# A change to a kernel

A Trainium2 kernel in Tile for eight cores. Each change is traced through the code before it is run; then its result is given, and at the end why.

## The inputs

From the reference program:

~~~python
kernel_name = 'mk_prb_d1_jaxref_r8_7db5b9'
~~~

The reference program's inputs, by name, type and shape, before any split over the cores:

~~~text
L0_attn_hidden_states: bfloat16 [16, 256, 256]
L0_attn_w_dkv: bfloat16 [128, 256]
L0_attn_w_q: bfloat16 [256, 256]
L0_attn_w_uk: bfloat16 [256, 128]
L0_attn_w_uv: bfloat16 [256, 128]
L0_attn_w_o: bfloat16 [256, 256]
L0_ffn_gate_w: bfloat16 [16, 256]
L0_ffn_expert_gate_up: bfloat16 [16, 352, 256]
L0_ffn_expert_down: bfloat16 [16, 256, 176]
L0_ffn_shared_gate_up: bfloat16 [1408, 256]
L0_ffn_shared_down: bfloat16 [256, 704]
L0_ffn_shared_gate_vec: bfloat16 [1, 256]
~~~

## The kernel

This version passes the check below. Lines that stand in the diff are not repeated here, as marked.

~~~python
from concourse import mybir
import concourse.bass as bass
BF = mybir.dt.bfloat16
F32 = mybir.dt.float32
# ... lines 5 to 10 stand in the diff
    return {
        "L0_attn_hidden_states": (SHARD, None, None),
        "L0_ffn_expert_gate_up": (SHARD, None, None),
        "L0_ffn_expert_down": (SHARD, None, None),
        "L0_ffn_shared_down": (None, SHARD),
    }
def kernel(tc, ins, outs):
    nc = tc.nc
    out = outs[0]
    x_d = ins["L0_attn_hidden_states"]
    egu_d = ins["L0_ffn_expert_gate_up"]
    ed_d = ins["L0_ffn_expert_down"]
    sgu_d = ins["L0_ffn_shared_gate_up"]
    sd_d = ins["L0_ffn_shared_down"]
    with (
        tc.tile_pool(name="sb", bufs=1) as sb,
        tc.tile_pool(name="work", bufs=3) as work,
        tc.tile_pool(name="ps", bufs=1, space=bass.MemoryType.PSUM) as psp,
        tc.tile_pool(name="dr", bufs=1, space=bass.MemoryType.DRAM) as drp,
    ):
        cnt = [0]
        def ps(bank, shape, dtype=F32):
            cnt[0] += 1
            return psp.tile(shape, dtype, offset=bank * 2048, name=f"ps{cnt[0]}", tag=f"ps{cnt[0]}")
        def mm(o, l, r, start, stop=True):
            nc.tensor.matmul(o, l, r, start=start, stop=stop, skip_group_check=True)
        pid = nc.sync.partition_id()
        rot = [0]
        def nb():
            rot[0] += 1
            return (rot[0] - 1) % 8
        x_sb = sb.tile([128, 4, 256], BF, name="x_sb")
        nat = [sb.tile([128, 2, 256], BF, name=f"nat{c}") for c in range(4)]
        nd = sb.tile([128, 2, 440], BF, name="nd")
        wdkv = sb.tile([128, 256], BF, name="wdkv")
        wq = sb.tile([128, 2, 256], BF, name="wq")
        wuk = sb.tile([128, 2, 128], BF, name="wuk")
        wuv = sb.tile([128, 2, 128], BF, name="wuv")
        wo = sb.tile([128, 2, 256], BF, name="wo")
        gw = sb.tile([17, 256], BF, name="gw")
        egu = egu_d.rearrange("e (u i) h -> e i u h", u=2)
        sgu = sgu_d.rearrange("(u i) h -> i u h", u=2)
        nc.sync.dma_start(out=x_sb[:], in_=x_d.rearrange("b (q p) h -> p (b q) h", p=128))
# ... lines 54 to 85 stand in the diff
        wkT = sb.tile([128, 4, 4, 32], BF, name="wkT")
        nc.vector.memset(wkT[:], 0.0)
        posi = sb.tile([128, 256], F32, name="posi")
        nc.gpsimd.iota(posi[:], pattern=[[1, 256]], base=0, channel_multiplier=0,
                       allow_small_or_imprecise_dtypes=True)
        mhalf = sb.tile([128, 4], F32, name="mhalf")
        nc.vector.memset(mhalf[:], -0.5)
        ones = sb.tile([128, 128], BF, name="ones")
        nc.vector.memset(ones[:], 1.0)
# ... lines 95 to 106 stand in the diff
        for t in range(4):
            nc.vector.bn_stats(st[:, t, :], x_sb[:, t, :])
        for t in range(4):
            nc.vector.bn_aggr(mv[:, t, :], st[:, t, :])
        ve = sb.tile([128, 4], F32, name="ve")
        nc.vector.tensor_scalar(ve[:], mv[:, :, 1], 1e-5, None, op0=OP.add)
# ... lines 113 to 169 stand in the diff
            t0 = s * 256
            ev = cwd[0:16:2, t0:t0 + 256]
            od = cwd[1:16:2, t0:t0 + 256]
            sh = cwd[16:17, t0:t0 + 256].to_broadcast([8, 256])
            if c == 0:
                return eng.dma_start(out=W[s][0][:], in_=ev.partition_broadcast(128))
            if c == 1:
                eng.dma_start(out=W[s][1][0:48], in_=ev.partition_broadcast(48))
                return eng.dma_start(out=W[s][1][48:128], in_=od.partition_broadcast(80))
            if c == 2:
                eng.dma_start(out=W[s][2][0:96], in_=od.partition_broadcast(96))
                return eng.dma_start(out=W[s][2][96:128], in_=sh.partition_broadcast(32))
            return eng.dma_start(out=W3[s][:], in_=cwd[16, t0:t0 + 256].partition_broadcast(112))
# ... lines 183 to 191 stand in the diff
                    nc.tensor.transpose(t[:, o:o + n], nat[c][0:n, gu, kc * 128:(kc + 1) * 128], ident[0:n, 0:n])
            o0 = 4 * n
            for hc in range(2):
                nc.tensor.transpose(t[0:n, o0 + hc * 128:o0 + hc * 128 + 128],
                                    nd[:, hc, c * 128:c * 128 + n], ident[:])
            if c < 3:
                nc.scalar.copy(mine[c][:], t[:, 0:768])
# ... lines 199 to 361 stand in the diff
            mm(acc[s][:, tt, :], l, r, not started[s], True)
            started[s] = True
        def wo_step(s):
            for tt in range(2):
# ... lines 366 to 380 stand in the diff
                    if c < 3:
# ... lines 382 to 442 stand in the diff
~~~

## The check

Each version is built for the chip and then run in the instruction-level simulator with its race detector on. The run must end, and the outputs must be finite and agree with the reference within bounds. A version can fail by a data race, a semaphore race, a deadlock, NaN or inf, wrong values, a read of memory that it has not written, or a refusal by the build. The simulator fills memory that was never written with NaN and refuses most reads of bytes that still belong to an earlier tile. Tile gives a tile its slot at its first write; tiles of one tag take their slots in the order in which the code first writes them, while other ready work may be reordered; a deadlock over slots is found when the kernel is built.

## Change 1, to the kernel above

~~~diff
--- before.py
+++ after.py
@@ -5,6 +5,7 @@
 ACTF = mybir.ActivationFunctionType
 OP = mybir.AluOpType
 AX = mybir.AxisListType
+NEG = -1e30
 SHARD = ("core_a", "core_b", "hbm")
 GROUPS = [list(range(8))]
 def input_shard_spec():
@@ -54,32 +55,29 @@
         nc.scalar.dma_start(out=gw[0:16], in_=ins["L0_ffn_gate_w"][:, :])
         nc.scalar.dma_start(out=gw[16:17], in_=ins["L0_ffn_shared_gate_vec"][:, :])
         nc.sync.dma_start(out=nat[0][:], in_=egu[0, 0:128])
-        nc.scalar.dma_start(
-            out=nd[:, 0, 0:352].rearrange("p (e i) -> p e i", e=2),
-            in_=ed_d[:, 0:128, :].rearrange("e p i -> p e i"),
-        )
-        nc.sync.dma_start(
-            out=nd[:, 1, 0:352].rearrange("p (e i) -> p e i", e=2),
-            in_=ed_d[:, 128:256, :].rearrange("e p i -> p e i"),
-        )
+        for hc, eng in ((0, nc.scalar), (1, nc.sync)):
+            eng.dma_start(
+                out=nd[:, hc, 0:352].rearrange("p (e i) -> p e i", e=2),
+                in_=ed_d[:, hc * 128:(hc + 1) * 128, :].rearrange("e p i -> p e i"),
+            )
+        nc.sync.dma_start(out=nat[1][48:128], in_=egu[1, 0:80])
+        nc.sync.dma_start(out=nat[1][0:48], in_=egu[0, 128:176])
         nc.gpsimd.dma_start(out=wdkv[:], in_=ins["L0_attn_w_dkv"][:, :])
-        nc.sync.dma_start(out=wq[:], in_=ins["L0_attn_w_q"].rearrange("(c p) h -> p c h", p=128))
+        nc.gpsimd.dma_start(out=wq[:], in_=ins["L0_attn_w_q"].rearrange("(c p) h -> p c h", p=128))
         nc.sync.dma_start(out=wuk[:], in_=ins["L0_attn_w_uk"].rearrange("(c p) h -> p c h", p=128))
-        nc.sync.dma_start(out=nat[1][0:48], in_=egu[0, 128:176])
-        nc.sync.dma_start(out=nat[1][48:128], in_=egu[1, 0:80])
-        nc.sync.dma_start(out=wuv[:], in_=ins["L0_attn_w_uv"].rearrange("(c p) h -> p c h", p=128))
+        nc.sync.dma_start(out=nat[2][96:128], in_=sgu[bass.ds(pid * 88, 32)])
         nc.sync.dma_start(out=nat[2][0:96], in_=egu[1, 80:176])
-        nc.sync.dma_start(out=nat[2][96:128], in_=sgu[bass.ds(pid * 88, 32)])
         nc.sync.dma_start(out=nd[:, :, 352:440], in_=sd_d.rearrange("(c p) i -> p c i", p=128))
         nc.sync.dma_start(out=nat[3][0:56], in_=sgu[bass.ds(pid * 88 + 32, 56)])
-        nc.sync.dma_start(out=wo[:], in_=ins["L0_attn_w_o"].rearrange("(c p) h -> p c h", p=128))
+        nc.gpsimd.dma_start(out=wuv[:], in_=ins["L0_attn_w_uv"].rearrange("(c p) h -> p c h", p=128))
+        nc.gpsimd.dma_start(out=wo[:], in_=ins["L0_attn_w_o"].rearrange("(c p) h -> p c h", p=128))
         ident = sb.tile([128, 128], BF, name="ident")
         nc.vector.memset(ident[:], 0.0)
         nc.gpsimd.affine_select(out=ident[:], in_=ident[:], compare_op=OP.not_equal, fill=1.0,
                                 base=0, pattern=[[-1, 128]], channel_multiplier=1)
         mask4 = sb.tile([128, 4, 128], BF, name="mask4")
         nc.vector.memset(mask4[:], 0.0)
-        nc.gpsimd.affine_select(out=mask4[:], in_=mask4[:], compare_op=OP.is_ge, fill=-1e30,
+        nc.gpsimd.affine_select(out=mask4[:], in_=mask4[:], compare_op=OP.is_ge, fill=NEG,
                                 base=0, pattern=[[0, 4], [-1, 128]], channel_multiplier=1)
         wqT = sb.tile([128, 2, 4, 4, 32], BF, name="wqT")
         nc.vector.memset(wqT[:], 0.0)
@@ -95,12 +93,19 @@
         mine = [sb.tile([128, 768], BF, name=f"mine{c}") for c in range(3)]
         mine.append(sb.tile([128, 480], BF, name="mine3"))
         nc.vector.memset(mine[3][:], 0.0)
-        sel = sb.tile([128, 2], F32, name="sel")
-        nc.vector.tensor_reduce(sel[:], ident[:].rearrange("p (r c) -> p c r", r=4)[:, 16:18, :], axis=AX.X, op=OP.add)
+        E = sb.tile([128, 32], F32, name="E")
+        nc.vector.tensor_reduce(E[:], ident[:].rearrange("p (r c) -> p c r", r=4), axis=AX.X, op=OP.add)
+        qb = sb.tile([128, 8], F32, name="qb")
+        nc.vector.tensor_scalar(qb[:], E[:, 18:26], E[:, 16:17], None, op0=OP.add)
+        vb = sb.tile([128, 8], F32, name="vb")
+        nc.vector.memset(vb[:], 0.0)
+        for i in range(1, 8):
+            nc.vector.tensor_scalar(vb[:, i:], E[:, 17 + i:18 + i].to_broadcast([128, 8 - i]), vb[:, i:i + 1], None, op0=OP.add)
         vaug = sb.tile([128, 4, 16, 17], BF, name="vaug")
         nc.vector.memset(vaug[:, :, :, 16], 1.0)
         ka = sb.tile([128, 256], F32, name="ka")
         maskT4 = sb.tile([128, 4, 128], BF, name="maskT4")
+        nc.vector.memset(maskT4[:], 0.0)
         mx = [sb.tile([128, 4, 128], BF, name=f"mx{t}") for t in range(4)]
         st = sb.tile([128, 4, 6], F32, name="st")
         mv = sb.tile([128, 4, 2], F32, name="mv")
@@ -113,57 +118,65 @@
         rstd = sb.tile([128, 4], F32, name="rstd")
         nc.gpsimd.tensor_tensor(rstd[:], ve[:], mhalf[:], op=OP.pow)
         gT = sb.tile([128, 2, 17], BF, name="gT")
-        tg = ps(nb(), [128, 2, 18], BF)
-        for kc in range(2):
-            nc.tensor.transpose(tg[:, kc, 0:17], gw[:, kc * 128:(kc + 1) * 128], ident[0:17, 0:17])
-        nc.vector.tensor_copy(gT[:], tg[:, :, 0:17])
         xT = sb.tile([128, 2, 512], BF, name="xT")
-        t_ = ps(nb(), [128, 2, 512], BF)
-        for t in range(4):
-            for kc in range(2):
-                nc.tensor.transpose(t_[:, kc, t * 128:(t + 1) * 128], x_sb[:, t, kc * 128:(kc + 1) * 128], ident[:])
-        nc.scalar.copy(xT[:], t_[:])
-        S_ps = ps(nb(), [128, 17])
-        for kc in range(2):
-            mm(S_ps[:], ones[:], gT[:, kc, :], kc == 0)
-        L_ps = ps(nb(), [128, 4, 17])
-        for t in range(4):
-            for kc in range(2):
-                mm(L_ps[:, t, :], xT[:, kc, t * 128:(t + 1) * 128], gT[:, kc, :], kc == 0)
+        S_ps = ps(6, [128, 17])
+        L_ps = ps(7, [128, 4, 17])
+        def raw_transposes():
+            for kc in range(2):
+                t_ = ps(kc, [128, 512], BF)
+                for t in range(4):
+                    nc.tensor.transpose(t_[:, t * 128:(t + 1) * 128], x_sb[:, t, kc * 128:(kc + 1) * 128], ident[:])
+                if kc == 0:
+                    nc.scalar.copy(xT[:, kc], t_[:])
+                else:
+                    nc.vector.tensor_copy(xT[:, kc], t_[:])
+            tg = ps(5, [128, 2, 18], BF)
+            for kc in range(2):
+                nc.tensor.transpose(tg[:, kc, 0:17], gw[:, kc * 128:(kc + 1) * 128], ident[0:17, 0:17])
+            nc.vector.tensor_copy(gT[:], tg[:, :, 0:17])
+        def logits():
+            for kc in range(2):
+                mm(S_ps[:], ones[:], gT[:, kc, :], kc == 0)
+            for t in range(4):
+                for kc in range(2):
+                    mm(L_ps[:, t, :], xT[:, kc, t * 128:(t + 1) * 128], gT[:, kc, :], kc == 0)
         xn = sb.tile([128, 4, 256], BF, name="xn")
         for t in range(4):
             nc.vector.tensor_scalar(xn[:, t, :], x_sb[:, t, :], mv[:, t, 0:1], rstd[:, t:t + 1],
                                     op0=OP.subtract, op1=OP.mult)
-        sm_ = sb.tile([128, 4, 17], F32, name="sm_")
-        nc.vector.tensor_tensor(sm_[:], mv[:, :, 0:1].to_broadcast([128, 4, 17]),
-                                S_ps[:].unsqueeze(1).to_broadcast([128, 4, 17]), op=OP.mult)
-        lg = sb.tile([128, 4, 17], F32, name="lg")
-        nc.vector.tensor_tensor(lg[:], L_ps[:], sm_[:], op=OP.subtract)
-        nc.vector.tensor_tensor(lg[:], lg[:], rstd[:].unsqueeze(2).to_broadcast([128, 4, 17]), op=OP.mult)
-        sg = sb.tile([128, 4], F32, name="sg")
-        nc.scalar.activation(sg[:], lg[:, :, 16], ACTF.Tanh, scale=0.5)
-        top = sb.tile([128, 4, 8], F32, name="top")
-        for t in range(4):
-            nc.vector.max(top[:, t, :], lg[:, t, 0:16])
-        ex = sb.tile([128, 4, 16], F32, name="ex")
-        nc.vector.tensor_tensor(ex[:], lg[:, :, 0:16], top[:, :, 0:1].to_broadcast([128, 4, 16]), op=OP.subtract)
-        nc.scalar.activation(ex[:], ex[:], ACTF.Exp)
-        msk = sb.tile([128, 4, 16], F32, name="msk")
-        nc.vector.tensor_tensor(msk[:], lg[:, :, 0:16], top[:, :, 3:4].to_broadcast([128, 4, 16]), op=OP.is_ge)
-        cw = sb.tile([128, 4, 17], BF, name="cw")
-        nc.vector.tensor_scalar(cw[:, :, 16], sg[:], 0.5, 0.5, op0=OP.mult, op1=OP.add)
-        nc.vector.tensor_tensor(ex[:], ex[:], msk[:], op=OP.mult)
-        sm = sb.tile([128, 4], F32, name="sm")
-        nc.vector.tensor_reduce(sm[:], ex[:], axis=AX.X, op=OP.add)
-        nc.vector.reciprocal(sm[:], sm[:])
-        nc.vector.tensor_tensor(cw[:, :, 0:16], ex[:], sm[:].unsqueeze(2).to_broadcast([128, 4, 16]), op=OP.mult)
-        cwT_ps = ps(nb(), [17, 512], BF)
-        for t in range(4):
-            nc.tensor.transpose(cwT_ps[:, t * 128:(t + 1) * 128], cw[:, t, :], ident[:])
-        cwT = sb.tile([17, 512], BF, name="cwT")
-        nc.vector.tensor_copy(cwT[:], cwT_ps[:])
+        def router():
+            sm_ = sb.tile([128, 4, 17], F32, name="sm_")
+            nc.vector.tensor_tensor(sm_[:], mv[:, :, 0:1].to_broadcast([128, 4, 17]),
+                                    S_ps[:].unsqueeze(1).to_broadcast([128, 4, 17]), op=OP.mult)
+            lg = sb.tile([128, 4, 17], F32, name="lg")
+            nc.vector.tensor_tensor(lg[:], L_ps[:], sm_[:], op=OP.subtract)
+            nc.vector.tensor_tensor(lg[:], lg[:], rstd[:].unsqueeze(2).to_broadcast([128, 4, 17]), op=OP.mult)
+            sg = sb.tile([128, 4], F32, name="sg")
+            nc.scalar.activation(sg[:], lg[:, :, 16], ACTF.Tanh, scale=0.5)
+            top = sb.tile([128, 4, 8], F32, name="top")
+            for t in range(4):
+                nc.vector.max(top[:, t, :], lg[:, t, 0:16])
+            ex = sb.tile([128, 4, 16], F32, name="ex")
+            nc.vector.tensor_tensor(ex[:], lg[:, :, 0:16], top[:, :, 0:1].to_broadcast([128, 4, 16]), op=OP.subtract)
+            nc.scalar.activation(ex[:], ex[:], ACTF.Exp)
+            msk = sb.tile([128, 4, 16], F32, name="msk")
+            nc.vector.tensor_tensor(msk[:], lg[:, :, 0:16], top[:, :, 3:4].to_broadcast([128, 4, 16]), op=OP.is_ge)
+            cw = sb.tile([128, 4, 17], BF, name="cw")
+            nc.vector.tensor_scalar(cw[:, :, 16], sg[:], 0.5, 0.5, op0=OP.mult, op1=OP.add)
+            nc.vector.tensor_tensor(ex[:], ex[:], msk[:], op=OP.mult)
+            sm = sb.tile([128, 4], F32, name="sm")
+            nc.vector.tensor_reduce(sm[:], ex[:], axis=AX.X, op=OP.add)
+            nc.vector.reciprocal(sm[:], sm[:])
+            nc.vector.tensor_tensor(cw[:, :, 0:16], ex[:], sm[:].unsqueeze(2).to_broadcast([128, 4, 16]), op=OP.mult)
+            return cw
+        def router_out(cw):
+            cwT_ps = ps(6, [17, 512], BF)
+            for t in range(4):
+                nc.tensor.transpose(cwT_ps[:, t * 128:(t + 1) * 128], cw[:, t, :], ident[:])
+            cwT = sb.tile([17, 512], BF, name="cwT")
+            nc.vector.tensor_copy(cwT[:], cwT_ps[:])
+            nc.sync.dma_start(out=cwd[:], in_=cwT[:])
         cwd = drp.tile([17, 512], BF, name="cwd")
-        nc.sync.dma_start(out=cwd[:], in_=cwT[:])
         W = [[sb.tile([128, 8, 256], BF, name=f"W{s}{c}") for c in range(3)] for s in range(2)]
         W3 = [sb.tile([112, 256], BF, name=f"W3{s}") for s in range(2)]
         def load_w(eng, s, c):
@@ -183,9 +196,9 @@
         every = [sb.tile([128, 8, 768], BF, name=f"every{c}") for c in range(3)]
         every.append(sb.tile([128, 8, 480], BF, name="every3"))
         ROWS = [128, 128, 128, 56]
-        def prep(c):
+        def prep(c, bank):
             n = ROWS[c]
-            t = ps(nb(), [128, 1024], BF)
+            t = ps(bank, [128, 1024], BF)
             for kc in range(2):
                 for gu in range(2):
                     o = (kc * 2 + gu) * n
@@ -199,163 +212,180 @@
             else:
                 nc.scalar.copy(mine[c][:, 0:224], t[:, 0:224])
                 nc.scalar.copy(mine[c][0:56, 224:480], t[0:56, 224:480])
-        prep(0)
+        xnT = sb.tile([128, 2, 512], BF, name="xnT")
+        wdkvT = sb.tile([128, 2, 128], BF, name="wdkvT")
+        ckvT = sb.tile([128, 512], BF, name="ckvT")
+        qT = sb.tile([128, 4, 512], BF, name="qT")
+        kT = sb.tile([128, 4, 512], BF, name="kT")
+        woT = sb.tile([128, 2, 256], BF, name="woT")
+        wvT = sb.tile([128, 256], BF, name="wvT")
+        def attn_weights():
+            t_ = ps(4, [128, 2, 128], BF)
+            for kc in range(2):
+                nc.tensor.transpose(t_[:, kc, :], wdkv[:, kc * 128:(kc + 1) * 128], ident[:])
+            nc.vector.tensor_copy(wdkvT[:], t_[:])
+            t_ = ps(5, [128, 2, 16, 16], BF)
+            for kc in range(2):
+                for c in range(2):
+                    nc.tensor.transpose(t_[:, kc, c * 8:(c + 1) * 8, :], wq[:, c, kc * 128:(kc + 1) * 128], ident[:])
+            for kc in range(2):
+                nc.scalar.mul(wqT[:, kc, :, :, 0:16], t_[:, kc].rearrange("p (g r) d -> p g r d", g=4), 0.25)
+            t_ = ps(4, [128, 16, 16], BF)
+            for c in range(2):
+                nc.tensor.transpose(t_[:, c * 8:(c + 1) * 8, :], wuk[:, c, :], ident[:])
+            nc.vector.tensor_copy(wkT[:, :, :, 0:16], t_[:].rearrange("p (g r) d -> p g r d", g=4))
+        def xn_transposes():
+            for kc in range(2):
+                t_ = ps(2 + kc, [128, 512], BF)
+                for t in range(4):
+                    nc.tensor.transpose(t_[:, t * 128:(t + 1) * 128], xn[:, t, kc * 128:(kc + 1) * 128], ident[:])
+                if kc == 0:
+                    nc.scalar.copy(xnT[:, kc], t_[:])
+                else:
+                    nc.vector.tensor_copy(xnT[:, kc], t_[:])
+        def proj_ckv():
+            t_ = ps(6, [128, 512])
+            for kc in range(2):
+                mm(t_[:], wdkvT[:, kc, :], xnT[:, kc, :], kc == 0)
+            nc.scalar.copy(ckvT[:], t_[:])
+        def proj_q(gp, bank):
+            t_ = ps(bank, [128, 2, 512])
+            for i in range(2):
+                for kc in range(2):
+                    mm(t_[:, i, :], wqT[:, kc, 2 * gp + i].rearrange("p r d -> p (r d)"), xnT[:, kc, :], kc == 0)
+            src = t_[:].rearrange("p g (s b j) -> p g s b j", s=2, b=8)
+            dst = qT[:, 2 * gp:2 * gp + 2, :].rearrange("p g (s b j) -> p g s b j", s=2, b=8)
+            for i in range(8):
+                nc.scalar.activation(dst[:, :, :, i, :], src[:, :, :, i, :], ACTF.Identity, bias=qb[:, i:i + 1])
+        def proj_k(g, bank):
+            t_ = ps(bank, [128, 2, 256])
+            mm(t_[:].rearrange("p a b -> p (a b)"), wkT[:, g].rearrange("p r d -> p (r d)"), ckvT[:], True)
+            nc.vector.tensor_tensor(kT[:, g, :].rearrange("p (a b) -> p a b", a=2), t_[:],
+                                    ka[:].unsqueeze(1).to_broadcast([128, 2, 256]), op=OP.add)
+        def proj_v(banks):
+            t_ = ps(banks[0], [128, 256], BF)
+            for c in range(2):
+                nc.tensor.transpose(t_[:, c * 128:(c + 1) * 128], wuv[:, c, :], ident[:])
+            nc.scalar.copy(wvT[:], t_[:])
+            for t in range(4):
+                t_ = ps(banks[1 + t % 2], [128, 256])
+                mm(t_[:], ckvT[:, t * 128:(t + 1) * 128], wvT[:], True)
+                nc.scalar.copy(vaug[:, t, :, 0:16], t_[:].rearrange("p (h d) -> p h d", h=16))
+        def proj_o(bank):
+            t_ = ps(bank, [128, 2, 256], BF)
+            for c in range(2):
+                for kc in range(2):
+                    nc.tensor.transpose(t_[:, kc, c * 128:(c + 1) * 128], wo[:, c, kc * 128:(kc + 1) * 128], ident[:])
+            nc.scalar.copy(woT[:], t_[:])
+        nc.gpsimd.affine_select(out=maskT4[:], in_=maskT4[:], compare_op=OP.is_ge, fill=NEG,
+                                base=0, pattern=[[0, 4], [1, 128]], channel_multiplier=-1)
+        nc.vector.tensor_scalar(ka[:], posi[:], 0.0625, E[:, 16:17], op0=OP.mult, op1=OP.mult)
+        nc.vector.tensor_scalar(ka[:], ka[:], E[:, 17:18], None, op0=OP.add)
+        nc.vector.scalar_tensor_tensor(ka[:].rearrange("p (b j) -> p b j", b=8), vb[:].unsqueeze(2).to_broadcast([128, 8, 32]),
+                                       NEG, ka[:].rearrange("p (b j) -> p b j", b=8), op0=OP.mult, op1=OP.add)
+        with tc.manual_schedule(engines={mybir.EngineType.PE}):
+            raw_transposes()
+            prep(0, 4)
+            logits()
+            prep(1, 3)
+            xn_transposes()
+            attn_weights()
+            proj_ckv()
+            proj_q(0, 0)
+        cw = router()
+        with tc.manual_schedule(engines={mybir.EngineType.PE}):
+            router_out(cw)
+            proj_q(1, 2)
+            prep(2, 7)
+            for g in range(4):
+                proj_k(g, 4 + g % 2)
+            prep(3, 6)
         with tc.collective(replica_groups=GROUPS, shared_outs=[e[:] for e in every], sems=4) as cc:
             def bc(c):
                 cc.remote_dma_broadcast_einops(every[c][:], mine[c][:], remote_sem=cc.sems[c],
                                                repeat="R p f -> S p R f")
             bc(0)
+            bc(1)
             last = load_w(nc.gpsimd, 0, 0)
-            for c in range(1, 4):
-                prep(c)
-                with tc.issue_after(last.ins):
-                    bc(c)
-                    last = load_w(nc.gpsimd, 0, c)
+            with tc.issue_after(last.ins):
+                bc(2)
+                last = load_w(nc.gpsimd, 0, 1)
+            with tc.issue_after(last.ins):
+                bc(3)
+                last = load_w(nc.gpsimd, 0, 2)
+            load_w(nc.gpsimd, 0, 3)
             for c in range(4):
                 cc.wait_inc(cc.sems[c], 16, acquire=[every[c][:]])
         gu3 = sb.tile([128, 4, 8, 56], BF, name="gu3")
         wd3 = sb.tile([112, 4, 256], BF, name="wd3")
-        xnT = sb.tile([128, 2, 512], BF, name="xnT")
-        t_ = ps(nb(), [128, 2, 512], BF)
-        for t in range(4):
-            for kc in range(2):
-                nc.tensor.transpose(t_[:, kc, t * 128:(t + 1) * 128], xn[:, t, kc * 128:(kc + 1) * 128], ident[:])
-        nc.vector.tensor_copy(xnT[:], t_[:])
-        wdkvT = sb.tile([128, 2, 128], BF, name="wdkvT")
-        t_ = ps(nb(), [128, 2, 128], BF)
-        for kc in range(2):
-            nc.tensor.transpose(t_[:, kc, :], wdkv[:, kc * 128:(kc + 1) * 128], ident[:])
-        nc.vector.tensor_copy(wdkvT[:], t_[:])
-        t_ = ps(nb(), [128, 2, 16, 16], BF)
-        for kc in range(2):
-            for c in range(2):
-                nc.tensor.transpose(t_[:, kc, c * 8:(c + 1) * 8, :], wq[:, c, kc * 128:(kc + 1) * 128], ident[:])
-        for kc in range(2):
-            nc.scalar.mul(wqT[:, kc, :, :, 0:16], t_[:, kc].rearrange("p (g r) d -> p g r d", g=4), 0.25)
-        t_ = ps(nb(), [128, 16, 16], BF)
-        for c in range(2):
-            nc.tensor.transpose(t_[:, c * 8:(c + 1) * 8, :], wuk[:, c, :], ident[:])
-        nc.vector.tensor_copy(wkT[:, :, :, 0:16], t_[:].rearrange("p (g r) d -> p g r d", g=4))
-        nc.vector.tensor_scalar(ka[:], posi[:], 0.0625, None, op0=OP.mult)
-        nc.vector.tensor_scalar(ka[:], ka[:], sel[:, 0:1], sel[:, 1:2], op0=OP.mult, op1=OP.add)
         for t in range(4):
             nc.gpsimd.memset(mx[t][:], 0.0)
-        nc.gpsimd.memset(maskT4[:], 0.0)
-        nc.gpsimd.affine_select(out=maskT4[:], in_=maskT4[:], compare_op=OP.is_ge, fill=-1e30,
-                                base=0, pattern=[[0, 4], [1, 128]], channel_multiplier=-1)
-        ckvT = sb.tile([128, 512], BF, name="ckvT")
-        t_ = ps(nb(), [128, 512])
-        for kc in range(2):
-            mm(t_[:], wdkvT[:, kc, :], xnT[:, kc, :], kc == 0)
-        nc.scalar.copy(ckvT[:], t_[:])
-        qT = sb.tile([128, 4, 512], BF, name="qT")
-        kT = sb.tile([128, 4, 512], BF, name="kT")
-        for g in range(4):
-            t_ = ps(nb(), [128, 512])
-            for kc in range(2):
-                mm(t_[:], wqT[:, kc, g].rearrange("p r d -> p (r d)"), xnT[:, kc, :], kc == 0)
-            nc.scalar.activation(qT[:, g, :], t_[:], ACTF.Identity, bias=sel[:, 0:1])
-            t_ = ps(nb(), [128, 2, 256])
-            mm(t_[:].rearrange("p a b -> p (a b)"), wkT[:, g].rearrange("p r d -> p (r d)"), ckvT[:], True)
-            nc.vector.tensor_tensor(kT[:, g, :].rearrange("p (a b) -> p a b", a=2), t_[:],
-                                    ka[:].unsqueeze(1).to_broadcast([128, 2, 256]), op=OP.add)
         pT = [[work.tile([128, 4, 4, 128], BF, name=f"pT{b}", tag=f"pT{b}", bufs=1) for b in range(3)] for s in range(2)]
         attnT = sb.tile([128, 2, 512], BF, name="attnT")
-        woT = sb.tile([128, 2, 256], BF, name="woT")
-        wvT = sb.tile([128, 256], BF, name="wvT")
-        def late_weights():
-            t_ = ps(nb(), [128, 256], BF)
-            for c in range(2):
-                nc.tensor.transpose(t_[:, c * 128:(c + 1) * 128], wuv[:, c, :], ident[:])
-            nc.scalar.copy(wvT[:], t_[:])
-            for t in range(4):
-                t_ = ps(nb(), [128, 256])
-                mm(t_[:], ckvT[:, t * 128:(t + 1) * 128], wvT[:], True)
-                nc.scalar.copy(vaug[:, t, :, 0:16], t_[:].rearrange("p (h d) -> p h d", h=16))
-            t_ = ps(nb(), [128, 2, 256], BF)
-            for c in range(2):
-                for kc in range(2):
-                    nc.tensor.transpose(t_[:, kc, c * 128:(c + 1) * 128], wo[:, c, kc * 128:(kc + 1) * 128], ident[:])
-            nc.scalar.copy(woT[:], t_[:])
-        def scores(bank, s, qt, kt, rp, transposed):
-            sc = ps(bank, [128, 2, 4, 128])
+        blocks = [(0, 0), (1, 0), (1, 1)]
+        flip = [0]
+        gub = [[4, 5]]
+        def gbank():
+            flip[0] += 1
+            return gub[0][flip[0] % len(gub[0])]
+        def scores(s, b, transposed):
+            qt, kt = blocks[b]
+            sc = ps(0, [128, 4, 4, 128])
             q0 = s * 256 + qt * 128
             k0 = s * 256 + kt * 128
-            diag = qt == kt
-            if diag:
-                for i in range(2):
-                    mm(sc[:, i], ident[:], (maskT4 if transposed else mask4)[:], True, False)
             for g in range(4):
-                for i in range(2):
-                    r = 2 * rp + i
+                for r in range(4):
                     p = slice(32 * r, 32 * r + 32)
                     if transposed:
-                        mm(sc[:, i, g, :], kT[p, g, k0:k0 + 128], qT[p, g, q0:q0 + 128], not diag)
+                        mm(sc[:, r, g, :], kT[p, g, k0:k0 + 128], qT[p, g, q0:q0 + 128], g == 0)
                     else:
-                        mm(sc[:, i, g, :], qT[p, g, q0:q0 + 128], kT[p, g, k0:k0 + 128], not diag)
+                        mm(sc[:, r, g, :], qT[p, g, q0:q0 + 128], kT[p, g, k0:k0 + 128], g == 0)
+            if qt == kt:
+                m = maskT4 if transposed else mask4
+                for t in range(4):
+                    for a in range(4):
+                        p = slice(32 * a, 32 * a + 32)
+                        mm(sc[:, (a + t) % 4, :, p], ident[p, :], m[p, :, p], False)
             return sc
-        blocks = [(0, 0), (1, 0), (1, 1)]
-        def mk_attn(s, banks):
-            nm = [sb.tile([128, 4, 4], F32, name=f"nm{s}{b}") for b in range(3)]
-            bi = [0]
-            def bank():
-                bi[0] += 1
-                return banks[(bi[0] - 1) % len(banks)]
-            def mxv(t):
-                return mx[t][:].rearrange("p g (r d) -> p r g d", r=4)[:, :, :, 17]
-            def p1(b, rp):
-                qt, kt = blocks[b]
-                sc = scores(bank(), s, qt, kt, rp, False)
-                nc.vector.tensor_reduce(nm[b][:, 2 * rp:2 * rp + 2, :], sc[:], axis=AX.X, op=OP.max, negate=True)
-                if b == 0 and rp == 1:
-                    nc.vector.tensor_copy(mxv(2 * s), nm[0][:])
-                if b == 2 and rp == 1:
-                    nc.vector.tensor_tensor(mxv(2 * s + 1), nm[1][:], nm[2][:], op=OP.min)
-            def tr(qt):
-                t_ = ps(bank(), [128, 4, 128], BF)
-                for g in range(4):
-                    nc.tensor.transpose(t_[:, g, :], mx[2 * s + qt][:, g, :], ident[:])
-                q0 = s * 256 + qt * 128
-                nc.vector.tensor_tensor(qT[:, :, q0:q0 + 128], qT[:, :, q0:q0 + 128], t_[:], op=OP.add)
-            def p2(b, rp):
-                qt, kt = blocks[b]
-                sc = scores(bank(), s, qt, kt, rp, True)
-                nc.scalar.activation(pT[s][b][:, 2 * rp:2 * rp + 2], sc[:], ACTF.Exp)
-            def pv(qt):
-                bk = bank()
-                o = ps(bk, [128, 16, 17])
-                bl = [(0, 0)] if qt == 0 else [(1, 0), (2, 1)]
-                for h in range(16):
-                    for i, (b, kt) in enumerate(bl):
-                        mm(o[:, h, :], pT[s][b][:, h % 4, h // 4, :], vaug[:, 2 * s + kt, h, :], i == 0, i == len(bl) - 1)
-                rc = work.tile([128, 16], F32, name="rc")
-                nc.vector.reciprocal(rc[:], o[:, :, 16])
-                at = work.tile([128, 16, 16], BF, name="at")
-                nc.vector.tensor_tensor(at[:], o[:, :, 0:16], rc[:].unsqueeze(2).to_broadcast([128, 16, 16]), op=OP.mult)
-                t_ = ps(bk + 1, [128, 2, 128], BF)
-                for c in range(2):
-                    nc.tensor.transpose(t_[:, c, :], at[:, c * 8:(c + 1) * 8, :].rearrange("p h d -> p (h d)"), ident[:])
-                q0 = s * 256 + qt * 128
-                nc.vector.tensor_copy(attnT[:, :, q0:q0 + 128], t_[:])
-            L = []
-            for b in range(3):
-                for rp in range(2):
-                    L.append(lambda b=b, rp=rp: p1(b, rp))
-            L.append(lambda: tr(0))
-            L.append(lambda: tr(1))
-            for b in range(3):
-                for rp in range(2):
-                    L.append(lambda b=b, rp=rp: p2(b, rp))
-            L.append(lambda: pv(0))
-            L.append(lambda: pv(1))
-            return L
-        a0 = mk_attn(0, [0, 2])
-        a1 = mk_attn(1, [0])
-        for f in a0[:6]:
-            f()
-        late_weights()
-        for f in a0[6:]:
-            f()
+        nm = [[sb.tile([128, 4, 4], F32, name=f"nm{s}{b}") for b in range(3)] for s in range(2)]
+        def mxv(t):
+            return mx[t][:].rearrange("p g (r d) -> p r g d", r=4)[:, :, :, 17]
+        def p1(s, b):
+            sc = scores(s, b, False)
+            for rp in range(2):
+                nc.vector.tensor_reduce(nm[s][b][:, 2 * rp:2 * rp + 2, :], sc[:, 2 * rp:2 * rp + 2], axis=AX.X, op=OP.max, negate=True)
+            if b == 0:
+                nc.vector.tensor_copy(mxv(2 * s), nm[s][0][:])
+            if b == 2:
+                nc.vector.tensor_tensor(mxv(2 * s + 1), nm[s][1][:], nm[s][2][:], op=OP.min)
+        def tr(s, qt):
+            t_ = ps(gbank(), [128, 4, 128], BF)
+            for g in range(4):
+                nc.tensor.transpose(t_[:, g, :], mx[2 * s + qt][:, g, :], ident[:])
+            q0 = s * 256 + qt * 128
+            nc.vector.tensor_tensor(qT[:, :, q0:q0 + 128], qT[:, :, q0:q0 + 128], t_[:], op=OP.add)
+        def p2(s, b):
+            sc = scores(s, b, True)
+            for rp in range(2):
+                nc.scalar.activation(pT[s][b][:, 2 * rp:2 * rp + 2], sc[:, 2 * rp:2 * rp + 2], ACTF.Exp)
+        def pv(s, qt):
+            bk = gbank()
+            o = ps(bk, [128, 16, 17])
+            bl = [(0, 0)] if qt == 0 else [(1, 0), (2, 1)]
+            for h in range(16):
+                for i, (b, kt) in enumerate(bl):
+                    mm(o[:, h, :], pT[s][b][:, h % 4, h // 4, :], vaug[:, 2 * s + kt, h, :], i == 0, i == len(bl) - 1)
+            rc = work.tile([128, 16], F32, name="rc")
+            nc.vector.reciprocal(rc[:], o[:, :, 16])
+            at = work.tile([128, 16, 16], BF, name="at")
+            nc.vector.tensor_tensor(at[:], o[:, :, 0:16], rc[:].unsqueeze(2).to_broadcast([128, 16, 16]), op=OP.mult)
+            return at
+        def at_out(s, qt, at):
+            t_ = ps(gbank(), [128, 2, 128], BF)
+            for c in range(2):
+                nc.tensor.transpose(t_[:, c, :], at[:, c * 8:(c + 1) * 8, :].rearrange("p h d -> p (h d)"), ident[:])
+            q0 = s * 256 + qt * 128
+            nc.vector.tensor_copy(attnT[:, :, q0:q0 + 128], t_[:])
         acc = [ps(6 + s, [128, 2, 256]) for s in range(2)]
         started = [False, False]
         def acc_mm(s, tt, l, r):
@@ -366,15 +396,16 @@
                 for c in range(2):
                     acc_mm(s, tt, attnT[:, c, s * 256 + tt * 128:s * 256 + tt * 128 + 128], woT[:, c, :])
         nc.vector.tensor_copy(gu3[:], every[3][:, :, 0:224].rearrange("p r (o i) -> p o r i", o=4))
-        nc.sync.dma_start(out=wd3[0:56], in_=every[3][0:56, 0:8:2, 224:480])
-        nc.sync.dma_start(out=wd3[56:112], in_=every[3][0:56, 1:8:2, 224:480])
-        for c in range(4):
-            load_w(nc.sync, 1, c)
-        flip = [0]
-        def moe(s, c, r, banks, tanh):
+        with tc.manual_schedule(engines={mybir.EngineType.SP}):
+            nc.sync.dma_start(out=wd3[0:56], in_=every[3][0:56, 0:8:2, 224:480])
+            nc.sync.dma_start(out=wd3[56:112], in_=every[3][0:56, 1:8:2, 224:480])
+            for c in range(4):
+                load_w(nc.sync, 1, c)
+        def moe(s, c, r, mode, tts=(0, 1)):
             n = 128 if c < 3 else 112
-            gu = ps(banks[flip[0] % len(banks)], [128, 2, 256])
-            flip[0] += 1
+            m = 128 * len(tts)
+            o0 = tts[0] * 128
+            gu = ps(gbank(), [128, 2, 256])
             for u in range(2):
                 for kc in range(2):
                     o = kc * 2 + u
@@ -382,61 +413,98 @@
                         l = every[c][:, r, o * 128:(o + 1) * 128]
                     else:
                         l = gu3[:, o, 2 * r:2 * r + 2, :].rearrange("p r i -> p (r i)")
-                    mm(gu[0:n, u, :], l, xnT[:, kc, s * 256:(s + 1) * 256], kc == 0, kc == 1)
-            w = W[s][c][:, r, :] if c < 3 else W3[s][:]
-            h = work.tile([128, 256], BF, name="h", bufs=6)
-            a = work.tile([128, 256], BF, name="a", bufs=4)
-            b = work.tile([128, 256], BF, name="b", bufs=4)
-            if tanh:
+                    mm(gu[0:n, u, 0:m], l, xnT[:, kc, s * 256 + o0:s * 256 + o0 + m], kc == 0, kc == 1)
+            w = (W[s][c][:, r, o0:o0 + m] if c < 3 else W3[s][:, o0:o0 + m])
+            h = work.tile([128, 256], BF, name="h", bufs=8)
+            a = work.tile([128, 256], BF, name="a", bufs=8)
+            b = work.tile([128, 256], BF, name="b", bufs=8)
+            h_, a_, b_ = h[0:n, 0:m], a[0:n, 0:m], b[0:n, 0:m]
+            g_, u_ = gu[0:n, 0, 0:m], gu[0:n, 1, 0:m]
+            if mode == "tanh":
                 th = work.tile([128, 256], F32, name="th", bufs=4)
-                us = work.tile([128, 256], BF, name="us", bufs=4)
-                nc.scalar.activation(th[0:n], gu[0:n, 0, :], ACTF.Tanh, scale=0.5)
-                nc.scalar.mul(us[0:n], gu[0:n, 1, :], 0.5)
-                nc.vector.scalar_tensor_tensor(a[0:n], th[0:n], 1.0, gu[0:n, 0, :], op0=OP.add, op1=OP.mult)
-                nc.gpsimd.tensor_tensor(b[0:n], us[0:n], w, op=OP.mult)
-                nc.vector.tensor_tensor(h[0:n], a[0:n], b[0:n], op=OP.mult)
+                us = work.tile([128, 256], BF, name="us", bufs=8)
+                nc.scalar.activation(th[0:n, 0:m], g_, ACTF.Tanh, scale=0.5)
+                nc.scalar.mul(us[0:n, 0:m], u_, 0.5)
+                nc.vector.scalar_tensor_tensor(a_, th[0:n, 0:m], 1.0, g_, op0=OP.add, op1=OP.mult)
+                nc.gpsimd.tensor_tensor(b_, us[0:n, 0:m], w, op=OP.mult)
+                nc.vector.tensor_tensor(h_, a_, b_, op=OP.mult)
+            elif mode == "silu2":
+                us = work.tile([128, 256], BF, name="us", bufs=8)
+                nc.scalar.activation(a_, g_, ACTF.Silu)
+                nc.scalar.copy(us[0:n, 0:m], u_)
+                nc.gpsimd.tensor_tensor(b_, us[0:n, 0:m], w, op=OP.mult)
+                nc.vector.tensor_tensor(h_, a_, b_, op=OP.mult)
             else:
-                nc.scalar.activation(a[0:n], gu[0:n, 0, :], ACTF.Silu)
-                nc.vector.tensor_tensor(b[0:n], a[0:n], gu[0:n, 1, :], op=OP.mult)
-                nc.gpsimd.tensor_tensor(h[0:n], b[0:n], w, op=OP.mult)
+                nc.scalar.activation(a_, g_, ACTF.Silu)
+                nc.vector.tensor_tensor(b_, a_, u_, op=OP.mult)
+                nc.gpsimd.tensor_tensor(h_, b_, w, op=OP.mult)
             wd = every[c][:, r, 512:768] if c < 3 else wd3[:, r, :]
             def down():
-                for tt in range(2):
-                    acc_mm(s, tt, h[0:n, tt * 128:(tt + 1) * 128], wd)
+                for i, tt in enumerate(tts):
+                    acc_mm(s, tt, h[0:n, i * 128:(i + 1) * 128], wd)
             return down
         yo = sb.tile([128, 2, 512], BF, name="yo")
         yall = [sb.tile([128, 8, 512], BF, name=f"yall{s}") for s in range(2)]
-        def finish(s):
-            nc.vector.tensor_tensor(yo[:, s, :].rearrange("p (a b) -> p a b", a=2), acc[s][:],
-                                    x_sb[:, 2 * s:2 * s + 2, :], op=OP.add)
-            with tc.collective(replica_groups=GROUPS, shared_outs=[yall[s][:]], sems=1) as cc:
-                cc.remote_dma_broadcast_einops(yall[s][:], yo[:, s, :], remote_sem=cc.sems[0],
+        def finish(s, tts=(0, 1)):
+            k = len(tts)
+            t0 = tts[0]
+            lo, hi = t0 * 256, (t0 + k) * 256
+            nc.vector.tensor_tensor(yo[:, s, lo:hi].rearrange("p (a b) -> p a b", a=k), acc[s][:, t0:t0 + k, :],
+                                    x_sb[:, 2 * s + t0:2 * s + t0 + k, :], op=OP.add)
+            ya = yall[s][:] if k == 2 else yhalf[t0][:]
+            with tc.collective(replica_groups=GROUPS, shared_outs=[ya], sems=1) as cc:
+                cc.remote_dma_broadcast_einops(ya, yo[:, s, lo:hi], remote_sem=cc.sems[0],
                                                repeat="R p f -> S p R f")
-                cc.wait_inc(cc.sems[0], 16, acquire=[yall[s][:]])
+                cc.wait_inc(cc.sems[0], 16, acquire=[ya])
             ov = out.rearrange("(r s) (t p) h -> s t p r h", s=2, p=128)
-            for tt in range(2):
-                nc.sync.dma_start(out=ov[s, tt], in_=yall[s][:, :, tt * 256:(tt + 1) * 256])
+            for i, tt in enumerate(tts):
+                nc.sync.dma_start(out=ov[s, tt], in_=ya[:, :, i * 256:(i + 1) * 256])
+        yhalf = [sb.tile([128, 8, 256], BF, name=f"yhalf{t}") for t in range(2)]
         chunks = [(c, r) for c in range(3) for r in range(8)] + [(3, j) for j in range(4)]
+        queue = [(0, c, r) for (c, r) in chunks] + [(1, c, r) for (c, r) in chunks]
         pend = []
-        LAG = 3
-        NT = 14
-        wo_step(0)
-        todo = list(a1)
-        for i, (c, r) in enumerate(chunks):
-            if todo:
-                todo.pop(0)()
-            pend.append(moe(0, c, r, [2, 3, 4, 5], i < NT))
+        LAG = 5
+        done = [0]
+        def chunk(mode):
+            s, c, r = queue[done[0]]
+            done[0] += 1
+            pend.append((s, moe(s, c, r, mode)))
             if len(pend) > LAG:
-                pend.pop(0)()
-        assert not todo
-        while pend:
-            pend.pop(0)()
-        finish(0)
-        wo_step(1)
-        for (c, r) in chunks:
-            pend.append(moe(1, c, r, [0, 1, 2, 3, 4, 5], False))
-            if len(pend) > LAG:
-                pend.pop(0)()
-        while pend:
-            pend.pop(0)()
-        finish(1)
+                pend.pop(0)[1]()
+        ats = {}
+        steps = []
+        for s in range(2):
+            for b in range(3):
+                steps.append((lambda s=s, b=b: p1(s, b), 3, "silu2"))
+            steps.append((lambda s=s: tr(s, 0), 0, "silu2"))
+            steps.append((lambda s=s: tr(s, 1), 0, "silu2"))
+            if s == 0:
+                steps.append((lambda: proj_v([4, 5, 4]), 0, "silu2"))
+                steps.append((lambda: proj_o(5), 0, "silu2"))
+        def do_pv(s, qt):
+            ats[s, qt] = pv(s, qt)
+        for s in range(2):
+            steps.append((lambda s=s: p2(s, 0), 2, "tanh"))
+            steps.append((lambda s=s: p2(s, 1), 1, "tanh"))
+            steps.append((lambda s=s: do_pv(s, 0), 1, "tanh"))
+            steps.append((lambda s=s: at_out(s, 0, ats[s, 0]), 1, "tanh"))
+            steps.append((lambda s=s: p2(s, 2), 3, "tanh"))
+            steps.append((lambda s=s: do_pv(s, 1), 1, "silu" if s else "tanh"))
+            steps.append((lambda s=s: at_out(s, 1, ats[s, 1]), 1, "silu" if s else "tanh"))
+            steps.append((lambda s=s: wo_step(s), 0, "tanh"))
+        finished = False
+        with tc.manual_schedule(engines={mybir.EngineType.PE, mybir.EngineType.Activation}):
+            for f, n, mode in steps:
+                f()
+                for _ in range(n):
+                    chunk(mode)
+                if not finished and done[0] >= 28 + LAG:
+                    finish(0)
+                    finished = True
+            assert finished
+            gub[0] = [0, 1, 2, 3, 4, 5]
+            while done[0] < 56:
+                chunk("silu")
+            while pend:
+                pend.pop(0)[1]()
+            finish(1)
~~~

### Trace

1. The diff in order.
 - Head: `NEG`. Loads of `nd`, `nat` and weights are reordered, and `wq`, `wuv`, `wo` move to the gpsimd queue.
 - Constants: `sel` becomes `E`, `qb`, `vb`; `maskT4` gets a vector memset.
 - Early PE work becomes functions with fixed banks: S_ps 6, L_ps 7, raw transposes 0, 1, 5.
 - The ckv, q and k projections move ahead of the collective, inside two PE-ordered blocks.
 - The collective issues bc(0), bc(1), then alternates weight loads and broadcasts on four semaphores.
 - `scores` takes banks 0 to 3 with 32-row mask matmuls; `gbank` rotates 4, 5; acc stays in 6, 7.
 - `moe` gets three modes and 8 buffers for `h`, `a`, `b`, `us`; `finish` can run inside the step loop; `yhalf` is new.

2. Loads. `nat[1]` still gets rows 0:48 and 48:128, `nat[2]` 0:96 and 96:128, `nat[3]` 0:56. `nd` gets both halves plus 352:440. The moved loads name no dtype change. Every byte keeps a writer.

3. Does `vb` encode a block mask? The trips run i=1 to 7, with `vb[:, i:] = E[:,17+i] + vb[:, i]`. Trip 1 sets blocks 1..7 to row 18; trip 2 sets 2..7 to rows 18 and 19; trip 7 sets block 7 to rows 18..24. Key block b thus has ones in rows 18..17+b. `qb[:, i]` is `E[:,18+i]+E[:,16]`, so query block i has a one in row 18+i. The product is NEG exactly when 18+i <= 17+b, that is i < b. Key blocks later than the query block are masked, once each. The scalar `vb[:, i:i+1]` is also overwritten by its own instruction, but a pointer scalar is one per-partition value converted on load, and column i receives the same value plus its addend once.

4. `ka`: position × 0.0625 × E16, plus E17, plus NEG·vb. Rows 16, 17 and 18..25 are separate, and the rest stay zero. `wqT` and `wkT` are zero in 16:32, so those q rows hold exactly the bias, and row 17 of `qT` is zero until `tr` adds the negated maximum. The old `sel` meaning is preserved.

5. First PE block, banks: raw 0, 1, 5; prep(0) 4; S 6 and L 7; prep(1) 3; xn 2, 3; weights 4, 5, 4; ckv 6; q 0-1. Does ckv in bank 6 deadlock, since `S_ps` is read by `router()`, which is written after the block? Only PE is ordered by the block. The DVE read of `S_ps` needs `mv` and the logits, both earlier on PE, so it can run before ckv. The wait is satisfiable and no cycle is formed.

6. Second block: `cwT_ps` 6 after ckv's copy, q 2-3, prep(2) 7 after the router reads L, k in 4, 5, prep(3) 6. `cw` depends on S, L, rstd only. `cwd` is created before `router_out` is called. No cycle here either.

7. `proj_q`: [128,2,512] F32 is 4096 bytes, two banks, each matmul filling one bank. The copies split 512 as 2·8·32, and eight activations cover all b, so all of `qT` is written. S, L and the `proj_v` groups close before the next start flag in their bank.

8. Collective: bc(0) and bc(1) need `mine[0..1]`; load (0,0) needs `cwd`; bc(2) needs prep(2), and bc(3) needs prep(3). None of these needs a received `every`. Each c has its own semaphore and a wait of 16, so no two increments share a wait.

9. `scores`: sc is 8192 bytes, bank r for head row r. For bank r, g=0 starts and clears the bank's bits; g=1, 2, 3 find clear bits and overwrite. Row tile r always writes bank r there, so no two row tiles meet in this part.

10. Mask matmuls: `mm(sc[:, (a + t) % 4, :, p], ident[p, :], m[p, :, p], False)`. K=32 at rows 32a adds mask rows p to columns p and zero to other rows. Over t=0..3 every bank gets all four diagonal blocks. Off-diagonal blocks are covered by step 3, so the values come out right, also for `maskT4`. The bits are set for every column by step 9, so the mask accumulates.

11. Can row tiles meet in one bank? At t=0, a=0..3 use banks 0..3; at t=1 they use 1, 2, 3, 0. Row tile 0 (fifth issued) writes bank 1, which row tile 1 (second issued) wrote three matmuls before. The Trainium skill's PSUM page says different row tiles may not access one bank at the same time, and software must ensure it. Its tensor engine page says matmuls start and end in program order. The fifth reuses row tile 0, so it must follow the first, which streams 128 columns and ends about one issue step before the second. Write spans thus separate or nearly touch; no semaphore orders them. In the rotation each group of four hits four banks, so adjacent matmuls never share one. The closest margin is three issues. This stays an open risk, not a shown collision.

12. `p1`, `tr`, `p2`: nm is [r,g] as sc is. b=0 fills mx[2s], b=2 the minimum of two negated maxima into mx[2s+1]. `tr(s,·)` comes after all p1 of s, and p2 after tr. The memsets of `mx` precede the `mxv` writes, and the tile tracks them. `vaug`, `wvT` and `woT` are written by `proj_v` and `proj_o` before `pv` and `wo_step`.

13. Step counts: p1 gives 9 for s=0 and 9 for s=1, so done=18. The p2 group of s=0 adds 2+1+1+1+3+1+1+0=10, so done=28, and `wo_step(0)` runs then. For s=1, 30, 31, 32, 33: at 33, with LAG 5, 28 downs have been popped, all of s=0. `finish(0)` follows with acc[0] complete. The loop ends at 38, and 18 more `silu` chunks bring 56. `assert finished` holds.

14. acc start: the first acc_mm of each s has start, which clears the bank; the other half overwrites clear bits. acc[0]'s first write is the down popped after chunk 6, and bank 6 was freed by prep(3)'s copies. acc[1] is first written by whichever comes first of its downs and `wo_step(1)`, and `started` handles either.

15. Slots: six `h` tiles can be pending, with 8 buffers. `gu` alternates 4, 5 with `tr`, `o`, `at_out`; each reader precedes the later writer in PE and Activation program order, and DVE is free. PE waits only on earlier work. After the steps, banks 0..3 are released by the last Exp.

16. Operands: gpsimd takes `us`, `b`, `w`, all SBUF. Each DVE instruction has at most one PSUM input, such as `g_`, `u_`, `t_` or `o`. `w` slices are n partitions wide, 112 for `W3`.

17. Space: the largest are every 44544, W and W3 25600, pT 12288, yall 16384, work about 22200, `yhalf` 8192 (never written), the rest about 59000 plus small tiles. The sum is near 191000 of about 212,800 bytes, so it fits with roughly 21 KB left.

18. `finish` with tts=(0,1): k=2, ya = yall[s], ov slices of 256 columns match. One semaphore per collective, wait 16. Pool waiting on peers needs only the sends the peers make from the same point, so no core waits on its own later work.

19. Weighing: values, slots, counts and order close. The riskiest access is the rotated mask write of step 10; the `(a + t) % 4` rotation keeps neighbouring row tiles in different banks, and in-order matmul completion supports it without proving it. A bank conflict there would be the first fault if any. The forecast is a pass.

Verdict before the run: it passes the check (chance of passing: 64 in 100).

### Result

The version failed with a data race.

~~~text
concourse.bass_interp.WorkerRaceCondition: Worker process crashed during simulation: 1 (exit code 1), 2 (exit code 1), 3 (exit code 1), 4 (exit code 1), 5 (exit code 1), 6 (exit code 1), 7 (exit code 1), 8 (exit code 1)
Worker 1 raised bass_rust.PsumBankConflict: PSUM bank conflict (core 0): PE WRITE(ps25_455) and the earlier PE WRITE(ps25_455) both use PSUM bank 1, partitions 0-31, and nothing orders them: the earlier instruction is PE instruction #192 and engine PE is only synchronized with PE instructions through #144. PSUM collision: two Tensor Engine matmuls from different row tiles (stationary operands at SBUF partitions 32 and 0, tiling mode 32x128) write the same PSUM bank quadrant (partitions 0-127 and 0-127) without ordering. The PE array runs different row tiles of one tiling mode concurrently; on  [cut]
Prior Instruction I-473 :  PE Matmult out=[dt.float32@ps25_455_set+544:[[2048, 128], [128, 4], [1, 32]]] in=[dt.bfloat16@mask4_141_set+16416:[[512, 32], [128, 4], [1, 32]], dt.bfloat16@ident_136_set+4096:[[128, 32], [1, 128]]] start_tensor_calc=False stop_tensor_calc=True tile_size=(32, 128) tile_position=(32, 0) ldweights=False  layer=timed_kernel
Current Instruction I-476 :  PE Matmult out=[dt.float32@ps25_455_set+512:[[2048, 128], [128, 4], [1, 32]]] in=[dt.bfloat16@mask4_141_set:[[512, 32], [128, 4], [1, 32]], dt.bfloat16@ident_136_set:[[128, 32], [1, 128]]] start_tensor_calc=False stop_tensor_calc=True tile_size=(32, 128) tile_position=(0, 0) ldweights=False  layer=timed_kernel
Prior Instruction Traceback:
File "kernel.py", line 498, in kernel
f()
File "kernel.py", line 478, in <lambda>
steps.append((lambda s=s, b=b: p1(s, b), 3, "silu2"))
File "kernel.py", line 354, in p1
sc = scores(s, b, False)
~~~

## Trying a fix

Step 11 named this pair: PE writes I-473 (row tile 32) and I-476 (row tile 0) meet in PSUM bank 1, ps25_455, unordered; the message is cut after "on". Program order is insufficient across row tiles of one tiling mode that write the same bank and quadrant. The mask needs 128-row matmuls, opening each bank before its single score row tile.

~~~diff
--- before.py
+++ after.py
@@ -334,17 +334,16 @@
             q0 = s * 256 + qt * 128
             k0 = s * 256 + kt * 128
+            diag = qt == kt
+            if diag:
+                m = maskT4 if transposed else mask4
+                for r in range(4):
+                    mm(sc[:, r], ident[:], m[:], True, False)
             for g in range(4):
                 for r in range(4):
                     p = slice(32 * r, 32 * r + 32)
                     if transposed:
-                        mm(sc[:, r, g, :], kT[p, g, k0:k0 + 128], qT[p, g, q0:q0 + 128], g == 0)
+                        mm(sc[:, r, g, :], kT[p, g, k0:k0 + 128], qT[p, g, q0:q0 + 128], g == 0 and not diag)
                     else:
-                        mm(sc[:, r, g, :], qT[p, g, q0:q0 + 128], kT[p, g, k0:k0 + 128], g == 0)
-            if qt == kt:
-                m = maskT4 if transposed else mask4
-                for t in range(4):
-                    for a in range(4):
-                        p = slice(32 * a, 32 * a + 32)
-                        mm(sc[:, (a + t) % 4, :, p], ident[p, :], m[p, :, p], False)
+                        mm(sc[:, r, g, :], qT[p, g, q0:q0 + 128], kT[p, g, k0:k0 + 128], g == 0 and not diag)
             return sc
         nm = [[sb.tile([128, 4, 4], F32, name=f"nm{s}{b}") for b in range(3)] for s in range(2)]
~~~

Each bank r now gets one full-height mask matmul, then only row tile r, the order that the passing version used. The start flag sits on the mask for diagonal blocks and on g = 0 otherwise. Later key blocks may receive the mask twice, about -2e30, still finite. No tile or byte is added. The remaining risk is a second fault in the later steps or in finish(0), which the stopped run may have hidden. Chance of passing: 84 in 100.

The patched version passed the check.

The run confirms the order of writes; the patched version was not run on a chip. The patch cures the fault. It gives up the 32-row mask matmuls that could overlap across banks. "The mask needs 128-row matmuls" is too strong: `ka` already masks later key blocks, so only the diagonal 32 by 32 triangles remain. By the code, row tile r could write each of these into bank r with a 32-row stationary operand whose ones are shifted to that triangle's partitions.

## Why change 1 failed

The deciding rule stands in the message and in the PSUM page of the Trainium skill: different row tiles may not write one bank at once, and software must ensure it. A chip is exposed too: the skill gives error 1004 for such writes at four or more columns, and these stream 128. The exact overlap at this distance was not run. The earlier kernel used full `ident[:]`, not 32-row tiles, for its mask.

The trace in hindsight. Steps 11 and 19 went wrong. Step 11 wrote "Write spans thus separate or nearly touch; no semaphore orders them" and left the pair "an open risk". In-order start and completion was taken as separation. By its own count the second matmul ends one issue step after the first, so the fifth, starting once the first is done streaming, can still run beside the second. Step 19's argument that neighbours use different banks did not answer that.

Step 18 is also loose about the wait of 16: `cc.wait_inc` by default executes nothing and itself holds no engine; this core's later accesses to the `acquire=` buffers wait. Three smaller slips do not bear on the fault: step 8 writes "no two increments share a wait", though each wait of 16 collects 2 from each of eight senders, and what holds is that no two broadcasts share a semaphore; step 5 puts `mv` "earlier on PE", but `nc.vector.bn_aggr` writes it, and step 6 says `cw` depends on "S, L, rstd only", though `sm_` also reads `mv`.

To carry over. When a change splits matmuls into row tiles, tabulate row tile against PSUM bank and 32-partition quadrant; writes from two row tiles of one tiling mode into the same bank and quadrant need a wait or an explicit drain between them, since PE queue order and in-order completion do not separate them.
